# A change to a kernel

A Trainium2 kernel in Tile for eight cores. Each change is traced through the code before it is run; then its result is given, and at the end why.

## The inputs

From the reference program:

~~~python
kernel_name = 'mk_seq_preln_d1_jaxref_r8_f6f91c'
~~~

The reference program's inputs, by name, type and shape, before any split over the cores:

~~~text
L0_attn_x: bfloat16 [16, 256, 128]
L0_attn_Wd_q_w: bfloat16 [128, 64]
L0_attn_Wd_q_b: bfloat16 [64]
L0_attn_Wu_q_w: bfloat16 [64, 128]
L0_attn_Wu_q_b: bfloat16 [128]
L0_attn_Wq_r_w: bfloat16 [64, 128]
L0_attn_Wq_r_b: bfloat16 [128]
L0_attn_Wk_r_w: bfloat16 [128, 128]
L0_attn_Wk_r_b: bfloat16 [128]
L0_attn_Wd_kv_w: bfloat16 [128, 64]
L0_attn_Wd_kv_b: bfloat16 [64]
L0_attn_Wu_k_w: bfloat16 [64, 128]
L0_attn_Wu_k_b: bfloat16 [128]
L0_attn_Wu_v_w: bfloat16 [64, 128]
L0_attn_Wu_v_b: bfloat16 [128]
L0_attn_Wo_w: bfloat16 [128, 128]
L0_attn_Wo_b: bfloat16 [128]
L0_ffn_gate_w: bfloat16 [128, 24]
L0_ffn_gate_b: bfloat16 [24]
L0_ffn_w1: bfloat16 [24, 128, 512]
L0_ffn_b1: bfloat16 [24, 512]
L0_ffn_w2: bfloat16 [24, 512, 128]
L0_ffn_b2: bfloat16 [24, 128]
~~~

## The kernel

This version passes the check below.

~~~python
import numpy as np
import concourse.bass as bass
import concourse.tile as tile
from concourse import mybir
from concourse.replica_groups import get_cc_xor_peer_info
BF = mybir.dt.bfloat16
F32 = mybir.dt.float32
U32 = mybir.dt.uint32
I32 = mybir.dt.int32
F16 = mybir.dt.float16
ACT = mybir.ActivationFunctionType
ALU = mybir.AluOpType
AX = mybir.AxisListType
NE = 24
def input_shard_spec():
    return {"L0_attn_x": (("core_a", "core_b", "hbm"), None, None)}
def _tables():
    import ml_dtypes
    bf = ml_dtypes.bfloat16
    p = np.arange(128)
    ident = np.eye(128, dtype=np.float32)
    bones = (p[:, None] // 8 == p[None, :] // 8).astype(np.float32)
    sel = np.zeros((128, 128), np.float32)
    sel[p % 32 == 0, :] = 1.0
    mask = np.stack([((p // 8) % 4 == j) for j in range(4)], 1).astype(np.float32)
    pos = np.arange(256, dtype=np.float32)[:, None]
    ids = np.arange(64, dtype=np.float32)
    theta = (np.float32(10000.0) ** (-2.0 * ids) / 64).astype(np.float32)
    r = (pos * theta[None]).astype(np.float32)
    order = np.concatenate([np.arange(0, 256, 2), np.arange(1, 256, 2)])
    cos, sin = np.cos(r).T[:, order], np.sin(r).T[:, order]
    cs = np.zeros((128, 2, 256), np.float32)
    cs[0::2, 0] = cos
    cs[1::2, 0] = cos
    cs[0::2, 1] = -sin
    cs[1::2, 1] = sin
    iota = np.tile(np.arange(NE, dtype=np.float32)[None], (128, 1))
    half = np.stack([(p < 64), (p >= 64)], 1).astype(np.float32)
    f32c = np.concatenate([mask, iota, half], 1).astype(np.float32)
    lt = (p[:, None] < p[None, :]).astype(np.float32)
    ones = np.ones((128, 128), np.float32)
    le = np.where(p[:, None] < NE, np.tile(p[:, None].astype(np.float32), (1, 128)), 0.0)
    i64 = np.tile(np.arange(1, 65, dtype=np.float32)[None], (128, 1))
    i64[:, int(CAP):] = -1.0
    i256 = np.tile(np.arange(1, 257, dtype=np.float32)[None], (128, 1))
    i8 = np.tile(np.arange(8, dtype=np.float32)[None], (128, 1))
    rr = np.zeros((128, 4, 12, 4), np.float32)
    rr[:, :, :, 0] = p[:, None, None]
    rr[:, :, :, 1] = 128.0 * np.arange(4)[None, :, None]
    bfa = ident.astype(bf)
    bfc = np.concatenate([bones, lt, ones, le, i64, i256, i8, rr.reshape(128, 192), sel], 1).astype(bf)
    i512 = np.tile(np.arange(512)[None], (128, 1)).astype(np.float16)
    return bfa, bfc, f32c, cs.astype(np.float16), i512
NWARM = 7
SAFE2 = (80.0 * 12.0) ** 2
CAP = 64.0
NV = 6
def moe(nc, tc, cp, wp, d):
    I, lt, ones, le, i64, i256, i8c, half = (d[k] for k in ("I", "lt", "ones", "le", "i64", "i256", "i8c", "half"))
    Rt, cw, M12, Mk, gk, xn2, ident, i512, gates1, b1p, b2p, w1, w2, x1, mine = (d[k] for k in (
        "Rt", "cw", "M12", "Mk", "gk", "xn2", "ident", "i512", "gates1", "b1p", "b2p", "w1", "w2", "x1", "mine"))
    V, T, S, Gp = nc.vector, nc.tensor, nc.scalar, nc.gpsimd
    ENG = mybir.EngineType
    with tc.tile_pool(name="psX", bufs=2, space=bass.MemoryType.PSUM) as psX, \
            tc.tile_pool(name="psH", bufs=3, space=bass.MemoryType.PSUM) as psH, \
            tc.tile_pool(name="psY", bufs=1, space=bass.MemoryType.PSUM) as psY:
        rk1 = cp.tile([128, 4, NE], BF, name="rk1")
        nb = cp.tile([128, 2], F32, name="nb")
        nbm = cp.tile([128, 1 + NE], BF, name="nbm")
        se = cp.tile([128, 2], F32, name="se")
        ntot = cp.tile([128, 1], I32, name="ntot")
        st63 = cp.tile([128, NE], F32, name="st63")
        Eb = cp.tile([128, NV], BF, name="Eb")
        Eb2 = cp.tile([128, NV], BF, name="Eb2")
        eid = cp.tile([1, NV], I32, name="eid")
        v1 = cp.tile([128, 4, NE], F32, name="v1")
        pk = cp.tile([128, 8], F32, name="pk")
        v2 = cp.tile([128, 2, 4, NE], F32, name="v2")
        w1o = cp.tile([128, NV, 512], BF, name="w1o")
        w2o = cp.tile([128, NV, 4, 128], BF, name="w2o")
        Po = cp.tile([128, 8, 256], BF, name="Po")
        Ro = cp.tile([128, 8, 4], BF, name="Ro")
        cwT = cp.tile([128, 4, 128], BF, name="cwT")
        prc = cp.tile([128, 4, NE], F32, name="prc")
        acc = psY.tile([128, 4, 128], F32, tag="acc", name="acc")
        b1v = b1p[:].rearrange("p (f c) -> p c f", c=4)
        w1v = w1[:].rearrange("p e (f c) -> p e c f", c=4)
        w1ov = w1o[:].rearrange("p e (f c) -> p e c f", c=4)
        st = {}
        NC = 7
        R1 = 32 * (NV - 4)
        def build_P(ch):
            Pm = wp.tile([128, 4, 4, 64], BF, tag="Pm", name="Pm", bufs=3)
            st["P", ch] = Pm
            for t in range(4):
                V.tensor_tensor(Pm[:, t], i64[:, None, :].to_broadcast([128, 4, 64]), rk1[:, t, 4 * ch:4 * ch + 4, None].to_broadcast([128, 4, 64]), ALU.is_equal)
        def blocks(k):
            return (64, (2, 2), ident[:, 4 * k:4 * k + 4]) if k < 6 else (32, (4, NV - 4), Eb[:])
        def bias1(k):
            bw, pers, Eh = blocks(k)
            for G in range(2):
                per = pers[G]
                ph = psH.tile([128, per, 4, bw], F32, tag="ph", name="ph")
                st["h", k, G] = ph
                for c in range(4):
                    T.matmul(ph[:, :, c, :], b1v[:, c, :], Eh[:, G * pers[0]:G * pers[0] + per, None].to_broadcast([128, per, bw]), start=(c == 0), stop=True, skip_group_check=True)
        def gather(k):
            px = psX.tile([128, 256], F32, tag="px", name="px")
            st["pi", k] = pi = psY.tile([128, 64], F32, tag="pi", name="pi")
            if k < 6:
                Pf = st["P", k][:].rearrange("p t e r -> p t (e r)")
                for t in range(4):
                    T.matmul(px[:], xn2[:, t, :], Pf[:, t, :], start=(t == 0), stop=(t == 3))
                for G in range(2):
                    for t in range(4):
                        T.matmul(pi[:, 4 * G:4 * G + 4], Pf[:, t, G * 128:(G + 1) * 128], Rt[:, t, 2 * k + G, :], start=(t == 0), stop=(t == 3))
            else:
                for q in range(8):
                    T.matmul(px[:, 0:32 * NV], xn2[:, q % 4, :], Po[:, q, 0:32 * NV], start=(q == 0), stop=(q == 7))
                for G in range(2):
                    for q in range(8):
                        T.matmul(pi[:, 4 * G:4 * G + 3], Po[:, q, G * 128:(G + 1) * 128], Ro[:, q, 0:3], start=(q == 0), stop=(q == 7))
            xg = wp.tile([128, 256], BF, tag="xg", name="xg")
            st["x", k] = xg
            w = 256 if k < 6 else 32 * NV
            S.copy(xg[:, 0:w], px[:, 0:w])
        def info(k):
            pi = st["pi", k]
            n = 4 if k < 6 else 3
            inf = wp.tile([128, 2, 4], F32, tag="inf", name="inf")
            V.tensor_copy(inf[:, :, 0:n], pi[:, 0:8].rearrange("p (g c) -> p g c", g=2)[:, :, 0:n])
            tg = wp.tile([128, 2, 2], F32, tag="tg", name="tg")
            st["tg", k] = tg
            Gp.tensor_tensor(tg[:, 0, :], inf[:, :, 0], inf[:, :, 1], ALU.add)
            if k < 6:
                ga = wp.tile([128, 2, 2], F32, tag="ga", name="ga")
                Gp.tensor_tensor(ga[:], inf[:, :, 2:4], half[:, None, :].to_broadcast([128, 2, 2]), ALU.mult)
                Gp.tensor_tensor(tg[:, 1, :], ga[:, :, 0], ga[:, :, 1], ALU.add)
            else:
                Gp.tensor_copy(tg[:, 1, :], inf[:, :, 2])
        def mm1(k):
            bw, pers, _ = blocks(k)
            for G in range(2):
                ph, per = st["h", k, G], pers[G]
                for i in range(per):
                    for c in range(4):
                        w = w1v[:, 4 * k + G * 2 + i, c, :] if k < 6 else w1ov[:, G * 4 + i, c, :]
                        T.matmul(ph[:, i, c, :], w, st["x", k][:, G * 128 + i * bw:G * 128 + (i + 1) * bw], start=False, stop=True, skip_group_check=True)
                hT = wp.tile([128, per, 4, bw], BF, tag="hT", name="hT", bufs=4)
                S.activation(hT[:], ph[:], ACT.Gelu)
                st["g", k, G] = hT
        def mm2(k):
            bw, pers, _ = blocks(k)
            py = psY.tile([128, 2, 128], F32, tag="py", name="py")
            for G in range(2):
                for c in range(4):
                    for i in range(pers[G]):
                        w = w2[:, 4 * k + G * 2 + i, c, :] if k < 6 else w2o[:, G * 4 + i, c, :]
                        T.matmul(py[i * bw:(i + 1) * bw, G, :], st["g", k, G][:, i, c, :], w, start=(c == 0), stop=(c == 3), tile_position=(0, i * bw), skip_group_check=True)
            yb = wp.tile([128, 2, 128], BF, tag="yb", name="yb")
            st["y", k] = yb
            if k < 6:
                S.copy(yb[:], py[:])
            else:
                S.copy(yb[:, 0], py[:, 0])
                V.tensor_copy(yb[0:R1, 1], py[0:R1, 1])
        def scatter(k):
            tg = st["tg", k]
            for G in range(2):
                C = wp.tile([128, 512], BF, tag="C", name="C", bufs=4)
                V.tensor_scalar(C[:], i512[:], tg[:, 0, G:G + 1], tg[:, 1, G:G + 1], ALU.is_equal, ALU.mult)
                st["C", k, G] = C
        def combine(k):
            for G, t in [(G, t) for G in range(2) for t in range(4)]:
                n = R1 if k == NC - 1 and G else 128
                T.matmul(acc[:, t, :], st["C", k, G][0:n, t * 128:(t + 1) * 128], st["y", k][0:n, G, :], start=False, stop=True, skip_group_check=True)
        with tc.manual_schedule(engines={ENG.PE, ENG.DVE, ENG.Activation, ENG.Pool}):
            bias1(0)
            dummy = cp.tile([128, 1], F32, name="dummy")
            S.activation(dummy[:], M12[:, 3, 0:1], ACT.Gelu)
            prk = psX.tile([128, 4, NE], F32, tag="px", name="prk")
            for t in range(4):
                for u in range(t):
                    T.matmul(prk[:, t, :], ones, M12[:, u, 0:NE], start=(u == 0), stop=False)
                T.matmul(prk[:, t, :], lt, M12[:, t, 0:NE], start=(t == 0), stop=True)
            pcn = psY.tile([128, 64], F32, tag="pi", name="pcn")
            for t in range(4):
                T.matmul(pcn[:, 0:1], M12[:, t, :], ones[:, 0:1], start=(t == 0), stop=(t == 3))
            V.scalar_tensor_tensor(rk1[:], prk[:], 1.0, M12[:, :, 0:NE], ALU.add, ALU.mult)
            S.copy(prc[:], prk[:])
            build_P(0)
            V.tensor_scalar(nb[:, 0:1], pcn[:, 0:1], 1.0 / 32.0, -(CAP - 31.0) / 32.0 - 0.5 + 1.0 / 64.0, ALU.mult, ALU.add)
            gates1()
            V.tensor_scalar(nb[:, 0:1], nb[:, 0:1], 8388608.0, -8388608.0, ALU.add, ALU.add)
            gather(0)
            build_P(1)
            V.tensor_scalar(nb[:, 0:1], nb[:, 0:1], 0.0, None, ALU.max)
            V.tensor_copy(nbm[:, 0:1], nb[:, 0:1])
            V.tensor_scalar(nbm[:, 1:], lt[:, 0:NE], nb[:, 0:1], None, ALU.mult)
            info(0)
            Gp.tensor_copy(Ro[:, :, 0:2], Rt[:, :, 0, 0:2][:, None].to_broadcast([128, 2, 4, 2]))
            Gp.tensor_copy(Ro[:, :, 2], gk[:].rearrange("p k t -> p (k t)"))
            more = None
            for k in range(NC):
                mm1(k)
                if k + 1 < NC:
                    gather(k + 1)
                    if k + 2 < 6:
                        build_P(k + 2)
                    info(k + 1)
                if k == 0:
                    pst = psY.tile([128, 64], F32, tag="py", name="pst")
                    T.matmul(pst[:, 0:1], lt, nbm[:, 0:1], start=True, stop=True)
                    T.matmul(pst[:, 1:1 + NE], ones, nbm[:, 1:], start=True, stop=True)
                    T.matmul(pst[:, 32:33], ones, nbm[:, 0:1], start=True, stop=True)
                    V.tensor_copy(se[:, 0:1], pst[:, 0:1])
                    V.tensor_tensor(se[:, 1:2], pst[:, 0:1], nb[:, 0:1], ALU.add)
                    V.tensor_scalar(ntot[:], pst[:, 32:33], float(-NV), 0.0, ALU.add, ALU.max)
                    V.tensor_scalar(st63[:], pst[:, 1:1 + NE], 32.0, -(CAP - 1.0), ALU.mult, ALU.add)
                    V.tensor_scalar(Eb2[:], i8c[:, 0:NV], se[:, 1:2], None, ALU.is_lt)
                    V.scalar_tensor_tensor(Eb[:], i8c[:, 0:NV], se[:, 0:1], Eb2[:], ALU.is_ge, ALU.mult)
                scatter(k)
                if k == 0:
                    tcw = psX.tile([128, 4, 128], BF, tag="px", name="tcw")
                    for t in range(4):
                        T.transpose(tcw[:, t, :], cw[:, t, :], ident)
                    S.copy(cwT[:], tcw[:])
                    pei = psY.tile([128, 64], F32, tag="py", name="pei")
                    T.matmul(pei[:, 0:NV], le, Eb[:], start=True, stop=True)
                    V.tensor_copy(eid[:], pei[0:1, 0:NV])
                    _, vals = nc.values_load_multi_w_load_instructions(eid[0:1, :], engines=[ENG.SP], min_val=0, max_val=NE - 1,
                                                                       skip_runtime_bounds_check_because="one-hot times iota of 24 is in 0..23")
                    for z in range(NV):
                        nc.sync.dma_start(out=w1o[:, z, :], in_=I["w1"][bass.ds(vals[z], 1)].rearrange("o d f -> d (o f)"))
                        nc.sync.dma_start(out=w2o[:, z], in_=I["w2"][bass.ds(vals[z], 1)].rearrange("o (p c) d -> p (o c) d", c=4))
                    V.tensor_tensor(v1[:], prc[:], st63[:, None, :].to_broadcast([128, 4, NE]), ALU.add)
                    V.scalar_tensor_tensor(v1[:], prc[:], CAP, v1[:], ALU.is_ge, ALU.mult)
                    Gp.tensor_tensor(v2[:], Mk[:], v1[:, None].to_broadcast([128, 2, 4, NE]), ALU.mult)
                if k == 1:
                    V.tensor_reduce(pk[:], v2[:].rearrange("p k t e -> p (k t) e"), AX.X, ALU.add)
                if k in (2, 3):
                    for q in range(4 * k - 8, 4 * k - 4):
                        V.tensor_scalar(Po[:, q, :], i256, pk[:, q:q + 1], None, ALU.is_equal)
                if k:
                    mm2(k - 1)
                if k + 1 < NC:
                    bias1(k + 1)
                if k == 1:
                    for t in range(4):
                        T.matmul(acc[:, t, :], cwT[:, t, :], b2p[:], start=(t == 0), stop=True, skip_group_check=True)
                if k:
                    combine(k - 1)
            mm2(NC - 1)
            combine(NC - 1)
        _, (more,) = nc.values_load_multi_w_load_instructions(ntot[0:1, 0:1], min_val=0, max_val=64, skip_runtime_bounds_check_because="at most 1024 / 32 blocks")
        with tc.If(more > 0, preferred_fallthrough_block=False):
            V.tensor_scalar(pk[:], pk[:], -32.0 * NV, None, ALU.add)
            V.tensor_scalar(se[:], se[:], float(-NV), None, ALU.add)
            with tc.For_i(0, more):
                Pb = wp.tile([128, 8, 32], BF, tag="Pb", name="Pb")
                V.tensor_tensor(Pb[:], i256[:, None, 0:32].to_broadcast([128, 8, 32]), pk[:, :, None].to_broadcast([128, 8, 32]), ALU.is_equal)
                E = wp.tile([128, 3], F32, tag="E", name="E")
                V.tensor_scalar(E[:, 0:1], se[:, 0:1], 0.0, None, ALU.is_le)
                V.tensor_scalar(E[:, 1:2], se[:, 1:2], 0.0, None, ALU.is_gt)
                Eh = wp.tile([128, 1], BF, tag="Eh", name="Eh")
                V.tensor_tensor(Eh[:], E[:, 0:1], E[:, 1:2], ALU.mult)
                pe = psY.tile([128, 64], F32, tag="pi", name="pe")
                T.matmul(pe[:, 0:1], le, Eh[:], start=True, stop=True)
                ei = wp.tile([1, 1], I32, tag="ei", name="ei")
                V.tensor_copy(ei[:], pe[0:1, 0:1])
                _, (ev,) = nc.values_load_multi_w_load_instructions(ei[0:1, 0:1], engines=[mybir.EngineType.SP], min_val=0, max_val=NE - 1,
                                                                    skip_runtime_bounds_check_because="one-hot times iota of 24 is in 0..23")
                wa = wp.tile([128, 512], BF, tag="wa", name="wa", bufs=1)
                wb = wp.tile([128, 4, 128], BF, tag="wb", name="wb", bufs=1)
                nc.sync.dma_start(out=wa[:], in_=I["w1"][bass.ds(ev, 1)].rearrange("o d f -> d (o f)"))
                nc.sync.dma_start(out=wb[:], in_=I["w2"][bass.ds(ev, 1)].rearrange("o (p c) d -> p (o c) d", c=4))
                px = psX.tile([128, 256], F32, tag="px", name="px")
                pi = psY.tile([128, 64], F32, tag="pi", name="pi")
                for q in range(8):
                    T.matmul(px[:, 0:32], xn2[:, q % 4, :], Pb[:, q, :], start=(q == 0), stop=(q == 7))
                for q in range(8):
                    T.matmul(pi[0:32, 0:3], Pb[:, q, :], Ro[:, q, 0:3], start=(q == 0), stop=(q == 7))
                xg = wp.tile([128, 32], BF, tag="xgl", name="xg")
                V.tensor_copy(xg[:], px[:, 0:32])
                inf = wp.tile([32, 4], F32, tag="infl", name="inf")
                V.tensor_copy(inf[:, 0:3], pi[0:32, 0:3])
                V.tensor_tensor(inf[:, 0:1], inf[:, 0:1], inf[:, 1:2], ALU.add)
                ph = psH.tile([128, 4, 32], F32, tag="ph", name="ph")
                for c in range(4):
                    T.matmul(ph[:, c, :], b1p[:].rearrange("p (f c) -> p c f", c=4)[:, c, :], Eh[:].to_broadcast([128, 32]), start=(c == 0), stop=True, skip_group_check=True)
                for c in range(4):
                    T.matmul(ph[:, c, :], wa[:].rearrange("p (f c) -> p c f", c=4)[:, c, :], xg[:], start=False, stop=True, skip_group_check=True)
                hT = wp.tile([128, 4, 32], BF, tag="hTl", name="hT")
                S.activation(hT[:], ph[:], ACT.Gelu)
                py = psY.tile([128, 128], F32, tag="py", name="py")
                for c in range(4):
                    T.matmul(py[0:32, :], hT[:, c, :], wb[:, c, :], start=(c == 0), stop=(c == 3))
                yb = wp.tile([32, 128], BF, tag="ybl", name="yb")
                S.copy(yb[:], py[0:32, :])
                C = wp.tile([32, 512], BF, tag="Cl", name="C")
                V.tensor_scalar(C[:], i512[0:32, :], inf[:, 0:1], inf[:, 2:3], ALU.is_equal, ALU.mult)
                po = psX.tile([128, 4, 128], F32, tag="px", name="po")
                for t in range(4):
                    T.matmul(po[:, t, :], C[:, t * 128:(t + 1) * 128], yb[:], start=(t == 0), stop=True, skip_group_check=True)
                V.tensor_tensor(x1[:], x1[:], po[:], ALU.add)
                V.tensor_scalar(pk[:], pk[:], -32.0, None, ALU.add)
                V.tensor_scalar(se[:], se[:], -1.0, None, ALU.add)
        for b in range(2):
            V.tensor_tensor(mine[b].rearrange("p (t d) -> p t d", t=2), x1[:, 2 * b:2 * b + 2], acc[:, 2 * b:2 * b + 2], ALU.add)
def kernel(tc, ins, outs):
    nc = tc.nc
    I = {k.replace("L0_attn_", "").replace("L0_ffn_", ""): v for k, v in ins.items()}
    bfa_np, bfc_np, f32c_np, cs_np, i512_np = _tables()
    bfa_d = nc.inline_tensor(bfa_np, name="bfa")
    bfc_d = nc.inline_tensor(bfc_np, name="bfc")
    f32c_d = nc.inline_tensor(f32c_np, name="f32c")
    cs_d = nc.inline_tensor(cs_np, name="cs")
    i512_d = nc.inline_tensor(i512_np, name="i512")
    V, T, S, G = nc.vector, nc.tensor, nc.scalar, nc.gpsimd
    from contextlib import ExitStack
    with ExitStack() as st:
        cp = st.enter_context(tc.tile_pool(name="const", bufs=1))
        wp = st.enter_context(tc.tile_pool(name="work", bufs=2))
        def row(v):
            return v.rearrange("(o d) -> o d", o=1)
        WP = cp.tile([128, 4, 128], BF, name="WP")
        WC = cp.tile([128, 3, 128], BF, name="WC")
        BR = cp.tile([128, 4, 128], BF, name="BR")
        wd = cp.tile([128, 128], BF, name="wd")
        BG = cp.tile([128, 128 + NE], BF, name="BG")
        b1p = cp.tile([128, 512], BF, name="b1p")
        b2p = cp.tile([128, 128], BF, name="b2p")
        nh = cp.tile([128, 4], F32, name="nh")
        M12 = cp.tile([128, 4, 128], BF, name="M12")
        cw = cp.tile([128, 4, 128], BF, name="cw")
        vaug = cp.tile([128, 4, 16, 9], BF, name="vaug")
        V.memset(BR[:], 0.0)
        V.memset(WP[:, 2:4, :], 0.0)
        V.memset(nh[:, 0:2], -0.5)
        V.memset(nh[:, 2:4], float(np.e))
        V.memset(WP[64:128, 0, :], 0.0)
        V.memset(WC[:], 0.0)
        V.memset(M12[:], 0.0)
        for t_ in (BG, b1p, b2p):
            V.memset(t_[:], 0.0)
        V.memset(vaug[:], 1.0)
        x_sb = cp.tile([128, 2, 2, 128], BF, name="x_sb")
        ident_t = cp.tile([128, 128], BF, name="ident_sb")
        cs = cp.tile([128, 2, 256], F16, name="cs_sb")
        f32c = cp.tile([128, 6 + NE], F32, name="f32c_sb")
        bfc = cp.tile([128, bfc_np.shape[1]], BF, name="bfc_sb")
        wo = cp.tile([128, 128], BF, name="wo")
        gw = cp.tile([128, NE], BF, name="gw")
        i512 = cp.tile([128, 512], F16, name="i512_sb")
        w1 = cp.tile([128, NE, 512], BF, name="w1")
        w2 = cp.tile([128, NE, 4, 128], BF, name="w2")
        SP = nc.sync
        def brow(q, out, n):
            q.dma_start(out=out, in_=row(I[n]))
        SP.dma_start(out=x_sb[:, 0], in_=I["x"][0].rearrange("(p q) d -> p q d", q=2))
        S.dma_start(out=ident_t[:], in_=bfa_d[:, :])
        S.dma_start(out=x_sb[:, 1], in_=I["x"][1].rearrange("(p q) d -> p q d", q=2))
        SP.dma_start(out=wd[:, 0:64], in_=I["Wd_q_w"][:, :])
        S.dma_start(out=wd[:, 64:128], in_=I["Wd_kv_w"][:, :])
        brow(G, WP[0:1, 3, :], "Wk_r_b")
        brow(G, WP[0:1, 2, :], "Wq_r_b")
        brow(G, BR[0:1, 1, :], "Wu_q_b")
        SP.dma_start(out=WP[:, 1, :], in_=I["Wk_r_w"][:, :])
        S.dma_start(out=WP[0:64, 0, :], in_=I["Wq_r_w"][:, :])
        brow(SP, BR[0:1, 0, 0:64], "Wd_q_b")
        brow(S, BR[0:1, 0, 64:128], "Wd_kv_b")
        SP.dma_start(out=cs[:], in_=cs_d[:, :, :])
        S.dma_start(out=WC[0:64, 0, :], in_=I["Wu_q_w"][:, :])
        SP.dma_start(out=WC[64:128, 1, :], in_=I["Wu_k_w"][:, :])
        SP.dma_start(out=f32c[:], in_=f32c_d[:, :])
        SP.dma_start(out=WC[64:128, 2, :], in_=I["Wu_v_w"][:, :])
        SP.dma_start(out=bfc[:], in_=bfc_d[:, :])
        SP.dma_start(out=wo[:], in_=I["Wo_w"][:, :])
        SP.dma_start(out=gw[:], in_=I["gate_w"][:, :])
        SP.dma_start(out=b1p[0:NE, :], in_=I["b1"][:, :])
        SP.dma_start(out=b2p[0:NE, :], in_=I["b2"][:, :])
        SP.dma_start(out=i512[:], in_=i512_d[:, :])
        for q in range(6):
            e0 = q * 4
            SP.dma_start(out=w1[:, e0:e0 + 4, :], in_=I["w1"][e0:e0 + 4].rearrange("e d f -> d e f"))
            SP.dma_start(out=w2[:, e0:e0 + 4], in_=I["w2"][e0:e0 + 4].rearrange("e (p c) d -> p e c d", c=4))
        ident = ident_t[:]
        bones, lt, ones, le, i64, i256, i8c = (bfc[:, x:y] for x, y in ((0, 128), (128, 256), (256, 384), (384, 512), (512, 576), (576, 832), (832, 840)))
        rr = bfc[:, 840:1032].rearrange("p (t g c) -> p t g c", t=4, g=12)
        sel = bfc[:, 1032:1160]
        mask = f32c[:, 0:4]
        iota = f32c[:, 4:4 + NE]
        half = f32c[:, 4 + NE:6 + NE]
        Rt = cp.tile([128, 4, 12, 4], BF, name="Rt")
        Mk = cp.tile([128, 2, 4, NE], BF, name="Mk")
        gk = cp.tile([128, 2, 4], BF, name="gk")
        xn2 = cp.tile([128, 4, 128], BF, name="xn2")
        x1 = cp.tile([128, 4, 128], F32, name="x1")
        wsw = cp.tile([128, 4, 128], BF, name="wsw")
        bc = cp.tile([128, 9], F32, name="bc")
        x1T = cp.tile([128, 2, 2, 128], BF, name="x1T")
        gwc = cp.tile([128, 3, NE], F32, name="gwc")
        gwh = cp.tile([128, 2, NE], BF, name="gwh")
        negm = cp.tile([128, 2], F32, name="negm")
        s2 = WP[:].rearrange("p w (i two) -> p w i two", two=2)
        d2 = wsw[:].rearrange("p w (i two) -> p w i two", two=2)
        QT = cp.tile([128, 2, 256], BF, name="QT")
        KT = cp.tile([128, 2, 256], BF, name="KT")
        QM = cp.tile([128, 2, 4, 256], BF, name="QM")
        xn = cp.tile([128, 2, 2, 128], BF, name="xn")
        xnT = cp.tile([128, 2, 256], BF, name="xnT")
        ctT = cp.tile([128, 2, 256], BF, name="ctT")
        t12 = cp.tile([128, 2, 2, 2, 256], BF, name="t12")
        at = cp.tile([128, 2, 2, 4, 4, 8], BF, name="at")
        bnd = cp.tile([128, 2], F32, name="bnd")
        mv = cp.tile([128, 2, 2, 2], F32, name="mv")
        ve = cp.tile([128, 2, 2], F32, name="ve")
        vaug5 = vaug[:].rearrange("p t (g j) c -> p t g j c", j=4)
        D = bass.ds
        def ln_bn(src):
            bs = [wp.tile([128, 6], F32, tag="bs", name="bs", bufs=4) for t in range(2)]
            for t in range(2):
                V.bn_stats(bs[t][:], src(t))
            return bs
        def ln_agg(bs, w):
            for t in range(2):
                V.bn_aggr(mv[:, w, t, :], bs[t][:])
            V.tensor_scalar(ve[:, w, :], mv[:, w, :, 1], 1e-5, None, ALU.add)
        def ln_rs(w, act=False):
            rs = wp.tile([128, 2], F32, tag="rs", name="rs", bufs=4)
            if act:
                S.activation(rs[:], ve[:, w, :], ACT.Ln)
                S.activation(rs[:], rs[:], ACT.Exp, scale=-0.5)
            else:
                G.tensor_tensor(rs[:], ve[:, w, :], nh[:, 0:2], ALU.pow)
            return rs
        def ln_out(src, dst, w, rs):
            for t in range(2):
                V.tensor_scalar(dst(t), src(t), mv[:, w, t, 0:1], rs[:, t:t + 1], ALU.subtract, ALU.mult)
        ENG = mybir.EngineType
        with tc.tile_pool(name="psM", bufs=1, space=bass.MemoryType.PSUM) as psM, \
                tc.tile_pool(name="psO", bufs=1, space=bass.MemoryType.PSUM) as psO, \
                tc.tile_pool(name="psT", bufs=3, space=bass.MemoryType.PSUM) as psT:
            def m_tile(shape, dt, name):
                return psM.tile(shape, dt, tag="m", name=name)
            def acc_mm(out, l, r, start=False):
                T.matmul(out, l, r, start=start, stop=True, skip_group_check=True)
            def evac(b, out, in_, c):
                if b == 0:
                    S.activation(out, in_, ACT.Identity, bias=bc[:, c:c + 1])
                else:
                    V.tensor_scalar(out, in_, bc[:, c:c + 1], None, ALU.add)
            fr = {}
            def F_tp(b, cpy):
                tp = psO.tile([128, 2, 128], BF, tag="po", name="tp")
                for t in range(2):
                    T.transpose(tp[:, t, :], xn[:, b, t, :], ident)
                cpy(xnT[:, b], tp[:].rearrange("p a b -> p (a b)"))
            def F_ct(b, pct):
                acc_mm(pct, wd[:], xnT[:, b], start=True)
                evac(0, ctT[:, b], pct, 0)
            def rope(b, w, pr):
                for s in range(2):
                    V.scalar_tensor_tensor(t12[:, b, w, s, :], pr[:, s, :], bc[:, 1 + 2 * w + s:2 + 2 * w + s], cs[:, s, :], ALU.add, ALU.mult)
            def F_rk(b, prk):
                acc_mm(prk[:, 0, :], WP[:, 1, :], xnT[:, b], start=True)
                acc_mm(prk[:, 1, :], wsw[:, 1, :], xnT[:, b])
                rope(b, 1, prk)
            def F_rq(b, prq):
                acc_mm(prq[:, 0, :], WP[:, 0, :], ctT[:, b], start=True)
                acc_mm(prq[:, 1, :], wsw[:, 0, :], ctT[:, b])
                rope(b, 0, prq)
            def F_pk(b, pk, pq):
                acc_mm(pk, WC[:, 1, :], ctT[:, b], start=True)
                acc_mm(pq, WC[:, 0, :], ctT[:, b], start=(b == 0))
            def F_pi(b, pk):
                for s in range(2):
                    acc_mm(pk, ident, t12[:, b, 1, s, :])
                if b == 0:
                    evac(b, KT[:, b], pk, 6)
            def F_pq(b, pk, pq):
                for s in range(2):
                    acc_mm(pq, ident, t12[:, b, 0, s, :])
                if b == 0:
                    V.tensor_scalar(QM[:, b, 0, :], pq, bc[:, 5:6], mask[:, 0:1], ALU.add, ALU.mult)
                else:
                    evac(b, KT[:, b], pk, 6)
                evac(b, QT[:, b], pq, 5)
                for j in range(1 if b == 0 else 0, 4):
                    V.tensor_scalar(QM[:, b, j, :], QT[:, b], mask[:, j:j + 1], None, ALU.mult)
            def F_v(b):
                pv = m_tile([128, 2, 128], F32, "pv")
                for t in range(2):
                    acc_mm(pv[:, t, :], ctT[:, b, t * 128:(t + 1) * 128], WC[:, 2, :], start=(t == 0))
                V.tensor_copy(vaug[:, 2 * b:2 * b + 2, :, 0:8], pv[:].rearrange("p t (h d) -> p t h d", d=8))
            sqs = {}
            def squares(b):
                sqs[b] = sq = wp.tile([128, 2, 256], BF, tag="sq", name="sq")
                G.tensor_tensor(sq[:, 0, :], QT[:, b], QT[:, b], ALU.mult)
                G.tensor_tensor(sq[:, 1, :], KT[:, b], KT[:, b], ALU.mult)
            def bound(b):
                sq = sqs[b]
                pb = m_tile([128, 2, 256], F32, "pb")
                acc_mm(pb[:].rearrange("p a b -> p (a b)"), bones, sq[:].rearrange("p a b -> p (a b)"), start=True)
                mm = wp.tile([128, 2], F32, tag="mm", name="mm")
                V.tensor_reduce(mm[:], pb[:], AX.X, ALU.max)
                V.tensor_tensor(bnd[:, b:b + 1], mm[:, 0:1], mm[:, 1:2], ALU.mult)
            def st_mms(kt, qm, psts, nm=None):
                if nm is not None:
                    for g in range(4):
                        r = slice(32 * g, 32 * g + 32)
                        T.matmul(psts[g // 2][:, g % 2, :, :], sel[r, :], nm[r, None, :].to_broadcast([32, 2, 256]), start=True, stop=True, tile_position=(32 * g, 0))
                for kc in range(2):
                    for g in range(4):
                        r = slice(32 * g, 32 * g + 32)
                        T.matmul(psts[g // 2][:, g % 2, kc, :], kt[r, kc * 128:(kc + 1) * 128], qm[r, :], start=(nm is None and kc == 0), stop=True,
                                 tile_position=(32 * g, 0), skip_group_check=True)
            def st_tiles():
                return [psT.tile([128, 2, 2, 256], F32, tag="st", name="pst") for _ in range(2)]
            def exp_of(pst):
                pT = wp.tile([128, 2, 2, 256], BF, tag="pT", name="pT", bufs=6)
                S.activation(pT[:], pst[:], ACT.Exp, scale=1.0 / 12.0)
                return pT
            def pv_mms(pT, outs_, vs):
                for gi in range(2):
                    for qt in range(2):
                        for kc in range(2):
                            T.matmul(outs_(gi, qt), pT[:, gi, kc, qt * 128:(qt + 1) * 128], vs(gi, kc), start=(kc == 0), stop=(kc == 1))
            def norm(b, po):
                rec = wp.tile([128, 2, 16], F32, tag="rec", name="rec")
                V.reciprocal(rec[:], po[:, :, :, 8])
                V.tensor_tensor(at[:, b].rearrange("p q g j c -> p q (g j) c"), po[:, :, :, 0:8], rec[:, :, :, None].to_broadcast([128, 2, 16, 8]), ALU.mult)
            def T_o(b):
                ta = m_tile([128, 2, 128], BF, "ta")
                for qt in range(2):
                    T.transpose(ta[:, qt, :], at[:, D(b, 1), qt].rearrange("p o g j c -> p (o g j c)"), ident)
                aT = wp.tile([128, 2, 128], BF, tag="aT", name="aT")
                V.tensor_scalar(aT[:], ta[:], bc[:, 7:8], None, ALU.add)
                return aT
            def T_b(b, pw):
                for qt in range(2):
                    acc_mm(pw[:, qt, :], ident[:, 0:1].to_broadcast([128, 128]), BG[:, 0:128], start=(qt == 0))
                    acc_mm(pw[:, qt, :], ident, x_sb[:, D(b, 1), qt].rearrange("p o d -> p (o d)"))
            def T_bT(b, pwT, start):
                for qt in range(2):
                    acc_mm(pwT[:, qt, :], x_sb[:, D(b, 1), qt].rearrange("p o d -> p (o d)"), ident, start=(start and qt == 0))
            def T_w(b, aT, pw, pwT):
                for qt in range(2):
                    acc_mm(pw[:, qt, :], aT[:, qt, :], wo[:])
                acc_mm(pwT.rearrange("p a b -> p (a b)"), wo[:], aT[:].rearrange("p a b -> p (a b)"))
            def T_s(b, pw, pwT, act):
                bs = ln_bn(lambda t: pw[:, t, :])
                oT = x1T[:, D(b, 1)].rearrange("p o t d -> p (o t) d")
                if act:
                    S.activation(oT, pwT, ACT.Identity, bias=bc[:, 8:9])
                    S.copy(x1[:, D(2 * b, 2), :], pw)
                    ln_agg(bs, 1)
                    V.tensor_scalar(negm[:], mv[:, 1, :, 0], -1.0, None, ALU.mult)
                else:
                    ln_agg(bs, 1)
                    V.tensor_scalar(oT, pwT, bc[:, 8:9], None, ALU.add)
                    V.tensor_copy(x1[:, D(2 * b, 2), :], pw)
            def T_x(b, rs):
                ln_out(lambda t: x1[:, D(2 * b + t, 1), :].rearrange("p o d -> p (o d)"), lambda t: xn2[:, D(2 * b + t, 1), :].rearrange("p o d -> p (o d)"), 1, rs)
            def T_p(b):
                pg = m_tile([128, 2, NE], F32, "pg")
                for t in range(2):
                    for w in range(2):
                        acc_mm(pg[:, t, :], x1T[:, D(b, 1), t, :].rearrange("p o d -> p (o d)"), gwh[:, w, :], start=(t == 0 and w == 0))
                return pg
            def T_g(b, pg, rs, act):
                sl = D(2 * b, 2)
                lg = wp.tile([128, 2, NE], F32, tag="lg", name="lg")
                for t in range(2):
                    V.scalar_tensor_tensor(lg[:, t, :], pg[:, t, :], rs[:, t:t + 1], gwc[:, 2, :], ALU.mult, ALU.add)
                m8 = wp.tile([128, 2, 8], F32, tag="m8", name="m8")
                i8 = wp.tile([128, 2, 8], U32, tag="i8", name="i8")
                for t in range(2):
                    V.max(m8[:, t, :], lg[:, t, :])
                for t in range(2):
                    V.max_index(i8[:, t, :], m8[:, t, :], lg[:, t, :])
                dd = wp.tile([128, 2], F32, tag="dd", name="dd")
                V.tensor_tensor(dd[:], m8[:, :, 1], m8[:, :, 0], ALU.subtract)
                e2 = wp.tile([128, 2], F32, tag="e2", name="e2")
                if act:
                    S.activation(e2[:], dd[:], ACT.Exp)
                else:
                    G.tensor_tensor(e2[:], nh[:, 2:4], dd[:], ALU.pow)
                for k in range(2):
                    V.tensor_tensor(Mk[:, k, sl, :], iota[:, None, :].to_broadcast([128, 2, NE]), i8[:, :, k, None].to_broadcast([128, 2, NE]), ALU.is_equal)
                V.tensor_tensor(M12[:, sl, 0:NE], Mk[:, 0, sl, :], Mk[:, 1, sl, :], ALU.add)
                e2s[0] = e2
            e2s = {}
            def T_q(b):
                sl = D(2 * b, 2)
                e2 = e2s[0]
                gt = wp.tile([128, 2, 2], F32, tag="gt", name="gt")
                V.tensor_scalar(gt[:, 0, :], e2[:], 1.0, None, ALU.add)
                V.reciprocal(gt[:, 0, :], gt[:, 0, :])
                V.tensor_tensor(gt[:, 1, :], gt[:, 0, :], e2[:], ALU.mult)
                V.tensor_copy(gk[:, :, sl], gt[:])
            def T_c(b):
                sl = D(2 * b, 2)
                cw2 = wp.tile([128, 2, 2, NE], BF, tag="cw2", name="cw2")
                V.tensor_tensor(cw2[:], Mk[:, :, sl, :], gk[:, :, sl, None].to_broadcast([128, 2, 2, NE]), ALU.mult)
                V.tensor_tensor(cw[:, sl, 0:NE], cw2[:, 0], cw2[:, 1], ALU.add)
                V.tensor_copy(Rt[:, sl, :, 2:4], cw[:, sl, 0:NE].rearrange("p t (g c) -> p t g c", c=2))
            with tc.manual_schedule(engines={ENG.PE, ENG.DVE, ENG.Activation, ENG.Pool}):
                S.preload_act_table_set("natural_log_exp_and_others")
                stA, stB, stC = (psT.tile([128, 2, 2, 256], F32, tag="st", name="pr") for _ in range(3))
                pct = psO.tile([128, 256], F32, tag="po", name="pct")
                for _ in range(NWARM):
                    acc_mm(stB[:, 0].rearrange("p a b -> p (a b)"), M12[:, 0, :], M12[:].rearrange("p a b -> p (a b)"), start=True)
                def x_of(b):
                    return lambda t: x_sb[:, b, t, :]
                ln_agg(ln_bn(x_of(0)), 0)
                ln_out(x_of(0), lambda t: xn[:, 0, t, :], 0, ln_rs(0))
                brow(G, BR[0:1, 2, :], "Wu_k_b")
                for w in range(2):
                    V.tensor_copy(d2[:, :, :, w], s2[:, :, :, 1 - w])
                F_tp(0, V.tensor_copy)
                bs1 = ln_bn(x_of(1))
                pb_ = stC[:, 1, 0, :]
                cols = ((BR, 0), (WP, 2), (wsw, 2), (WP, 3), (wsw, 3), (BR, 1), (BR, 2), (BR, 3), (BG, 0))
                def col_mm(out, c):
                    src = cols[c][0][:, cols[c][1], :] if c < 8 else BG[:, 0:128]
                    acc_mm(out, src, ident[:, 0:1], start=True)
                for c in range(5):
                    col_mm(pb_[:, c:c + 1], c)
                V.tensor_copy(bc[:, 0:5], pb_[:, 0:5])
                pct = m_tile([128, 256], F32, "pct")
                F_ct(0, pct[:])
                F_rk(0, stA[:, 0])
                ln_agg(bs1, 0)
                rs1 = ln_rs(0)
                F_rq(0, stB[:, 0])
                ln_out(x_of(1), lambda t: xn[:, 1, t, :], 0, rs1)
                pb2 = stA[:, 1, 0, :]
                for c in (5, 6):
                    col_mm(pb2[:, c:c + 1], c)
                V.tensor_copy(bc[:, 5:7], pb2[:, 5:7])
                pq0 = m_tile([128, 256], F32, "pq0")
                F_pk(0, stC[:, 0, 0, :], pq0[:])
                F_pi(0, stC[:, 0, 0, :])
                F_pq(0, stC[:, 0, 0, :], pq0[:])
                F_tp(1, S.copy)
                F_ct(1, stC[:, 1, 1, :])
                brow(G, BR[0:1, 3, :], "Wu_v_b")
                brow(G, BG[0:1, 0:128], "Wo_b")
                brow(G, BG[0:1, 128:128 + NE], "gate_b")
                squares(0)
                G.tensor_copy(Rt[:], rr)
                G.memset(cw[:], 0.0)
                tiles, pTs, pos = {}, {}, {}
                def scores(p):
                    tiles[p] = st_tiles()
                    st_mms(KT[:, p // 4], QM[:, p // 4, p % 4], tiles[p])
                def pvs(p, gp):
                    b, j = p // 4, p % 4
                    if j == 0 and gp == 0:
                        pos[b] = psO.tile([128, 2, 16, 9], F32, tag="po", name="po")
                    pv_mms(pTs[p, gp], lambda gi, qt: pos[b][:, qt, 4 * (2 * gp + gi) + j, :], lambda gi, kc: vaug[:, 2 * b + kc, 4 * (2 * gp + gi) + j, :])
                scores(0)
                F_v(0)
                hold = {}
                def misc_tile():
                    hold["m"] = m_tile([128, 2, 256], F32, "pf")
                    return hold["m"]
                def verdict():
                    over = wp.tile([128, 2], BF, tag="over", name="over")
                    V.tensor_scalar(over[:], bnd[:], SAFE2, None, ALU.is_lt)
                    pf = m_tile([128, 2], F32, "pf")
                    acc_mm(pf[:], ones, over[:], start=True)
                    fs = wp.tile([1, 1], F32, tag="fs", name="fs")
                    V.tensor_reduce(fs[:], pf[0:1, :], AX.X, ALU.add)
                    V.tensor_scalar(flag[:], fs[:], -1.0, 256.0, ALU.mult, ALU.add)
                def late_consts():
                    pbv = m_tile([128, 128], F32, "pbv")
                    for c in (7, 8):
                        col_mm(pbv[:, c:c + 1], c)
                    acc_mm(pbv[:, 32:32 + NE], ones, gw[:], start=True)
                    acc_mm(pbv[:, 64:64 + NE], ident[:, 0:1].to_broadcast([128, 128]), BG[:, 128:128 + NE], start=True)
                    V.tensor_copy(bc[:, 7:9], pbv[:, 7:9])
                    V.tensor_copy(gwc[:, 2, :], pbv[:, 64:64 + NE])
                    V.scalar_tensor_tensor(gwc[:, 0, :], pbv[:, 32:32 + NE], -1.0 / 128.0, gw[:], ALU.mult, ALU.add)
                    G.tensor_copy(gwh[:, 0, :], gwc[:, 0, :])
                    G.tensor_tensor(gwh[:, 1, :], gwc[:, 0, :], gwh[:, 0, :], ALU.subtract)
                flag = cp.tile([1, 1], I32, name="flag")
                def pkq(f):
                    f(1, hold["m"][:, 1], hold["m"][:, 0])
                def rkq():
                    F_rk(1, psO.tile([128, 2, 256], F32, tag="po", name="prk1")[:])
                    F_rq(1, misc_tile()[:])
                def tail0(step):
                    pw = hold["pw"] if "pw" in hold else None
                    if step == 0:
                        hold["aT0"] = T_o(0)
                    elif step == 1:
                        hold["pw"] = m_tile([128, 4, 128], F32, "pw")
                        T_b(0, hold["pw"][:, 0:2])
                    elif step == 2:
                        T_bT(0, pw[:, 2:4], False)
                        T_w(0, hold["aT0"], pw[:, 0:2], pw[:, 2:4])
                        T_s(0, pw[:, 0:2], pw[:, 2:4], False)
                        hold["rs0"] = ln_rs(1)
                        T_x(0, hold["rs0"])
                def pre1():
                    hold["pw1"] = pw1 = psT.tile([128, 2, 4, 128], F32, tag="st", name="pw1")
                    T_b(1, pw1[:, 0, 0:2])
                    T_bT(1, pw1[:, 1, 0:2], True)
                fill = {(0, -1): rkq, (1, 0): lambda: (misc_tile(), pkq(F_pk)), (1, 1): lambda: (F_pi(1, hold["m"][:, 1]), pkq(F_pq), squares(1)),
                        (2, 1): lambda: F_v(1), (3, 0): lambda: bound(0), (3, 1): late_consts, (4, 1): lambda: bound(1), (5, 0): lambda: tail0(0), (5, 1): lambda: tail0(1),
                        (6, 0): lambda: tail0(2), (6, 1): lambda: T_g(0, T_p(0), hold["rs0"], False), (7, 0): pre1, (7, 1): verdict}
                for p in range(8):
                    pTs[p, 0] = exp_of(tiles[p][0])
                    if (p, -1) in fill:
                        fill[p, -1]()
                    if p < 7:
                        scores(p + 1)
                    if (p, 0) in fill:
                        fill[p, 0]()
                    if p > 4:
                        pvs(p - 1, 0)
                    if p:
                        pvs(p - 1, 1)
                    if p == 4:
                        norm(0, pos[0])
                    if p < 4 or p == 7:
                        pvs(p, 0)
                    pTs[p, 1] = exp_of(tiles[p][1])
                    if (p, 1) in fill:
                        fill[p, 1]()
                pvs(7, 1)
                norm(1, pos[1])
                aT = T_o(1)
                T_q(0)
                pw1 = hold["pw1"]
                T_w(1, aT, pw1[:, 0, 0:2], pw1[:, 1, 0:2])
                T_s(1, pw1[:, 0, 0:2], pw1[:, 1, 0:2], True)
            _, (unsafe,) = nc.values_load_multi_w_load_instructions(flag[0:1, 0:1], min_val=0, max_val=256, skip_runtime_bounds_check_because="a count of at most 256")
            with tc.If(unsafe > 0, preferred_fallthrough_block=False):
                with tc.For_i(0, 2) as b:
                    with tc.For_i(0, 4) as j:
                        qs = wp.tile([128, 256], BF, tag="qs", name="qs")
                        V.tensor_copy(qs[:], QM[:, D(b, 1), D(j, 1), :].rearrange("p a b c -> p (a b c)"))
                        ks = wp.tile([128, 256], BF, tag="ks", name="ks")
                        V.tensor_copy(ks[:], KT[:, D(b, 1), :].rearrange("p a c -> p (a c)"))
                        vs = wp.tile([128, 2, 4, 9], BF, tag="vs", name="vs")
                        V.tensor_copy(vs[:], vaug5[:, D(2 * b, 2), :, D(j, 1), :].rearrange("p t g o c -> p t g (o c)"))
                        mw = wp.tile([128, 2, 128], BF, tag="mw", name="mw")
                        V.memset(mw[:], 0.0)
                        for gp in range(2):
                            ps = psT.tile([128, 2, 2, 256], F32, tag="st", name="ps")
                            for qt in range(2):
                                for gi in range(2):
                                    g = 2 * gp + gi
                                    r = slice(32 * g, 32 * g + 32)
                                    T.matmul(ps[:, gi, qt, :], qs[r, qt * 128:(qt + 1) * 128], ks[r, :], start=True, stop=True, tile_position=(32 * g, 0))
                            V.tensor_reduce(mw[:].rearrange("p q (g c) -> p g q c", g=4)[:, 2 * gp:2 * gp + 2, :, 0], ps[:], AX.X, ALU.max, negate=True)
                        tm = m_tile([128, 2, 128], BF, "tm")
                        for qt in range(2):
                            T.transpose(tm[:, qt, :], mw[:, qt, :], ident)
                        nm = wp.tile([128, 256], BF, tag="nm", name="nm")
                        V.tensor_copy(nm[:], tm[:].rearrange("p a b -> p (a b)"))
                        psts = st_tiles()
                        st_mms(ks, qs, psts, nm)
                        po = psO.tile([128, 2, 4, 9], F32, tag="po", name="po")
                        for gp in range(2):
                            pv_mms(exp_of(psts[gp]), lambda gi, qt: po[:, qt, 2 * gp + gi, :], lambda gi, kc: vs[:, kc, 2 * gp + gi, :])
                        rec = wp.tile([128, 2, 4], F32, tag="recx", name="rec")
                        V.reciprocal(rec[:], po[:, :, :, 8])
                        V.tensor_tensor(at[:, D(b, 1), :, :, D(j, 1), :].rearrange("p o q g j c -> p (o q) g (j c)"), po[:, :, :, 0:8],
                                        rec[:, :, :, None].to_broadcast([128, 2, 4, 8]), ALU.mult)
                    aT = T_o(b)
                    pw = m_tile([128, 4, 128], F32, "pw")
                    T_b(b, pw[:, 0:2])
                    T_bT(b, pw[:, 2:4], False)
                    T_w(b, aT, pw[:, 0:2], pw[:, 2:4])
                    T_s(b, pw[:, 0:2], pw[:, 2:4], False)
                    V.tensor_scalar(negm[:], mv[:, 1, :, 0], -1.0, None, ALU.mult)
                    rs = ln_rs(1)
                    T_x(b, rs)
                    T_g(b, T_p(b), rs, False)
                    T_q(b)
                    T_c(b)
            with tc.manual_schedule(engines={ENG.PE, ENG.DVE, ENG.Activation, ENG.Pool}):
                rs = ln_rs(1, True)
                nmr = wp.tile([128, 2], F32, tag="nmr", name="nmr")
                G.tensor_tensor(nmr[:], negm[:], rs[:], ALU.mult)
                T_g(1, T_p(1), rs, True)
                for t in range(2):
                    S.activation(xn2[:, 2 + t, :], x1[:, 2 + t, :], ACT.Identity, bias=nmr[:, t:t + 1], scale=rs[:, t:t + 1])
                T_q(1)
                T_c(0)
        every = [cp.tile([128, 8, 256], BF, name="every%d" % b) for b in range(2)]
        for ev in every:
            G.memset(ev[:], 0.0)
        mine = [ev[:, 0, :] for ev in every]
        def gates1():
            sl = slice(2, 4)
            cw2 = wp.tile([128, 2, 2, NE], BF, tag="cw2", name="cw2")
            V.tensor_tensor(cw2[:], Mk[:, :, sl, :], gk[:, :, sl, None].to_broadcast([128, 2, 2, NE]), ALU.mult)
            V.tensor_tensor(cw[:, sl, 0:NE], cw2[:, 0], cw2[:, 1], ALU.add)
            V.tensor_copy(Rt[:, sl, :, 2:4], cw[:, sl, 0:NE].rearrange("p t (g c) -> p t g c", c=2))
        moe(nc, tc, cp, wp, dict(I=I, cw=cw, lt=lt, ones=ones, le=le, i64=i64, i256=i256, i8c=i8c, half=half, Rt=Rt, M12=M12, Mk=Mk, gk=gk, xn2=xn2,
                                 ident=ident, i512=i512, gates1=gates1, b1p=b1p, b2p=b2p, w1=w1, w2=w2, x1=x1, mine=mine))
        with tc.collective(replica_groups=[list(range(8))], shared_outs=[ev[:] for ev in every], sems=2) as cc:
            for arm in tc.SwitchCoreId([ENG.Pool]):
                rank = arm.logical % 8
                root = arm.logical - rank
                if rank:
                    to = get_cc_xor_peer_info(arm.logical, rank, node_id_4=arm.node_id_4)
                    for b in range(2):
                        cc.remote_dma(every[b][:, rank, :], mine[b], remote_sem=cc.sems[b], pid=to.peer_pid, routing_id=to.peer_routing_id, dma_engine_mask=to.peer_dma_mask)
                else:
                    cc.wait_entry_barrier(synchronizes=[ev[:] for ev in every])
                    n = sum(bin(get_cc_xor_peer_info(root + r, r, node_id_4=arm.node_id_4).peer_dma_mask).count("1") for r in range(1, 8))
                    for b in range(2):
                        cc.wait_inc(cc.sems[b], n, acquire=[every[b][:]])
        oT = outs[0][:, :, :].rearrange("(r b) (p q) d -> p b r (q d)", q=2, b=2)
        for q in range(4):
            (nc.sync, nc.scalar)[q % 2].dma_start(out=oT[:, q // 2, 4 * (q % 2):4 * (q % 2) + 4], in_=every[q // 2][:, 4 * (q % 2):4 * (q % 2) + 4, :])
~~~

## The check

Each version is built for the chip and then run in the instruction-level simulator with its race detector on. The run must end, and the outputs must be finite and agree with the reference within bounds. A version can fail by a data race, a semaphore race, a deadlock, NaN or inf, wrong values, a read of memory that it has not written, or a refusal by the build. The simulator fills memory that was never written with NaN and refuses most reads of bytes that still belong to an earlier tile. Tile gives a tile its slot at its first write; tiles of one tag take their slots in the order in which the code first writes them, while other ready work may be reordered; a deadlock over slots is found when the kernel is built.

## Change 1, to the kernel above

~~~diff
--- before.py
+++ after.py
@@ -306,7 +306,7 @@
                 V.tensor_scalar(pk[:], pk[:], -32.0, None, ALU.add)
                 V.tensor_scalar(se[:], se[:], -1.0, None, ALU.add)
         for b in range(2):
-            V.tensor_tensor(mine[b].rearrange("p (t d) -> p t d", t=2), x1[:, 2 * b:2 * b + 2], acc[:, 2 * b:2 * b + 2], ALU.add)
+            V.tensor_tensor(mine[b][:].rearrange("p o (t d) -> p (o t) d", t=2), x1[:, 2 * b:2 * b + 2], acc[:, 2 * b:2 * b + 2], ALU.add)
 def kernel(tc, ins, outs):
     nc = tc.nc
     I = {k.replace("L0_attn_", "").replace("L0_ffn_", ""): v for k, v in ins.items()}
@@ -391,6 +391,7 @@
         mask = f32c[:, 0:4]
         iota = f32c[:, 4:4 + NE]
         half = f32c[:, 4 + NE:6 + NE]
+        every = [cp.tile([128, 7, 256], BF, name="every%d" % b) for b in range(2)]
         Rt = cp.tile([128, 4, 12, 4], BF, name="Rt")
         Mk = cp.tile([128, 2, 4, NE], BF, name="Mk")
         gk = cp.tile([128, 2, 4], BF, name="gk")
@@ -685,6 +686,8 @@
                     V.scalar_tensor_tensor(gwc[:, 0, :], pbv[:, 32:32 + NE], -1.0 / 128.0, gw[:], ALU.mult, ALU.add)
                     G.tensor_copy(gwh[:, 0, :], gwc[:, 0, :])
                     G.tensor_tensor(gwh[:, 1, :], gwc[:, 0, :], gwh[:, 0, :], ALU.subtract)
+                    for ev in every:
+                        G.memset(ev[:], 0.0)
                 flag = cp.tile([1, 1], I32, name="flag")
                 def pkq(f):
                     f(1, hold["m"][:, 1], hold["m"][:, 0])
@@ -792,10 +795,7 @@
                     S.activation(xn2[:, 2 + t, :], x1[:, 2 + t, :], ACT.Identity, bias=nmr[:, t:t + 1], scale=rs[:, t:t + 1])
                 T_q(1)
                 T_c(0)
-        every = [cp.tile([128, 8, 256], BF, name="every%d" % b) for b in range(2)]
-        for ev in every:
-            G.memset(ev[:], 0.0)
-        mine = [ev[:, 0, :] for ev in every]
+        mine = [cp.tile([128, 1, 256], BF, name="mine%d" % b) for b in range(2)]
         def gates1():
             sl = slice(2, 4)
             cw2 = wp.tile([128, 2, 2, NE], BF, tag="cw2", name="cw2")
@@ -811,12 +811,15 @@
                 if rank:
                     to = get_cc_xor_peer_info(arm.logical, rank, node_id_4=arm.node_id_4)
                     for b in range(2):
-                        cc.remote_dma(every[b][:, rank, :], mine[b], remote_sem=cc.sems[b], pid=to.peer_pid, routing_id=to.peer_routing_id, dma_engine_mask=to.peer_dma_mask)
+                        cc.remote_dma(every[b][:, rank - 1, :], mine[b][:, 0, :], remote_sem=cc.sems[b], pid=to.peer_pid, routing_id=to.peer_routing_id, dma_engine_mask=to.peer_dma_mask)
                 else:
                     cc.wait_entry_barrier(synchronizes=[ev[:] for ev in every])
                     n = sum(bin(get_cc_xor_peer_info(root + r, r, node_id_4=arm.node_id_4).peer_dma_mask).count("1") for r in range(1, 8))
                     for b in range(2):
                         cc.wait_inc(cc.sems[b], n, acquire=[every[b][:]])
         oT = outs[0][:, :, :].rearrange("(r b) (p q) d -> p b r (q d)", q=2, b=2)
+        for b in range(2):
+            (nc.sync, nc.scalar)[b].dma_start(out=oT[:, b, 0:1], in_=mine[b][:])
         for q in range(4):
-            (nc.sync, nc.scalar)[q % 2].dma_start(out=oT[:, q // 2, 4 * (q % 2):4 * (q % 2) + 4], in_=every[q // 2][:, 4 * (q % 2):4 * (q % 2) + 4, :])
+            k0, k1 = ((0, 4), (4, 7))[q % 2]
+            (nc.sync, nc.scalar)[q % 2].dma_start(out=oT[:, q // 2, 1 + k0:1 + k1], in_=every[q // 2][:, k0:k1, :])
~~~

### Trace

1. The hunks, in order.
- The last add of `moe`: its output becomes `mine[b][:].rearrange("p o (t d) -> p (o t) d", t=2)`; it still reads SBUF `x1` and PSUM `acc`.
- `every` is now created before `Rt`, as two tiles [128, 7, 256] BF in pool `const`.
- `late_consts` gains two `G.memset(ev[:], 0.0)` on Pool, inside the first manual schedule.
- The old `every` tiles, their memsets and the slice `ev[:, 0, :]` go; `mine` becomes two tiles [128, 1, 256] BF.
- `cc.remote_dma` now targets slot `rank - 1` and takes `mine[b][:, 0, :]` as source.
- The output gains two DMAs from `mine`; the four from `every` cover slots 0:4 and 4:7, going to rows 1:5 and 5:8.

2. Space. Before: 2 × 8 × 256 × 2 = 8192 bytes per partition. After: 2 × 3584 + 2 × 512 = 8192. Both sizes are multiples of 128, so padding adds nothing. The names `every0`, `every1`, `mine0`, `mine1` are distinct, so with `bufs=1` each holds a slot of its own and none waits for another's release. The total is unchanged.

3. Shape of the add. `mine[b][:]` is [128, 1, 256]; `(t d)` with t=2 gives d=128, and `(o t)` gives 2, so the output is [128, 2, 128] with steps 128 and 1. `x1[:, 2 * b:2 * b + 2]` is [128, 2, 128], and so is the slice of `acc`. For b=0, tiles 0 and 1; for b=1, tiles 2 and 3. Partitions still come from dim 0. One input is in PSUM and the other in SBUF, which keeps to the Trainium skill's PSUM limit of one VectorE tensor input from PSUM. The output is bf16 in SBUF, so the PSUM rule on narrow writes does not apply.

4. Is `mine` fully written before it is read? The add covers columns 0 to 255 of all 128 partitions, for b=0 and b=1. It stands in `moe`, outside the `tc.If(more > 0...)`, so it runs on both paths. Remote DMA and output DMA come later in the trace and name the same tile, so the tracked RAW dependency orders them. Written in full.

5. Is `every` written on each core? `late_consts` is the fill at (3, 1): the loop over p from 0 to 7 reaches p=3, takes `(p, 1) in fill` and calls it once. `every` is a local of `kernel` assigned earlier, so the closure finds it. Each memset covers all 7 × 256 elements. GpSimd writing SBUF is legal, and PSUM is not touched. On a non-root core no peer writes `every`, so the last DMAs read zeros there; with slots 0..6 memset nothing is NaN.

6. Could the new place of the memsets block Pool? Their neighbours there are `G.tensor_tensor(gwh[:, 1, :], ...)` before, and next on Pool `squares`-style work is already past: after (3, 1) comes `ln_rs(1)` in `tail0(2)` at (6, 0). The memsets wait on nothing, because each is its tile's first access. The preceding `gwh` ops wait on DVE's `gwc`, and that DVE work waits on PE's `pbv` matmuls; none of these waits on the memsets. No cycle arises. The shared port with DVE can delay the one or the other, and it is a lock that is released after the instruction.

7. Removed block: which waits went with it? Formerly the memset preceded the add into `ev[:, 0, :]`, a WAW on the same tile. Now `mine` is a separate tile, so that wait has no object. The other role was that the entry handshake over `every` came after the add. With `every` memset early, readiness can be announced before `mine` is computed.

8. Does early readiness let a peer's write race? On the root the local accesses to `every` are: the memsets, the remote writes, the output reads. `shared_outs` names both tiles, so a peer's write follows the root's memset. Between the memset and the collective nothing else on the root touches these bytes: the add writes `mine`, and the unsafe branch writes `at`, `x1`, `xn2` and others. Could the slot still hold another tile then? The tag is private, so no earlier tile lived in it.

9. Slots by rank. Rank 1 writes slot 0, rank 4 writes slot 3, rank 7 writes slot 6, the last of 7. No two ranks share a slot, and none is out of bounds. Destination `every[b][:, rank - 1, :]` is [128, 256], and so is source `mine[b][:, 0, :]`. All cores build one program, so the address of `every` is the same on sender and receiver.

10. Semaphores. `n` still sums the bits of `peer_dma_mask` for r = 1..7, and each of seven senders makes one DMA per b to `cc.sems[b]`. The destination's 128 partitions and 512-byte rows are as before. The number of remote writes is unchanged, since the old rank loop also covered 1 to 7, and each b has a semaphore of its own. The root's wait acquires all of `every[b]`, which now holds exactly the bytes sent.

11. Is the root's read of `every` ordered? `acquire=[every[b][:]]` covers the tile, and the four DMAs read the tile after the switch, so Tile ties them to that wait. The root's own part now comes from `mine`, whose only writer is DVE; the DMA waits on the add, and no remote write touches it.

12. Output indices. `oT` is [128, 2, 8, 256]. For b=0, `oT[:, 0, 0:1]` is [128, 1, 256], matching `mine[0][:]`. For q=0: b 0, k 0:4, rows 1:5. For q=1: k 4:7, rows 5:8, three on each side. For q=3: b 1, rows 5:8. Rows 0, 1..4 and 5..7 make eight, each written once. Previously slot r went to row r; now slot r − 1 goes to row 1 + (r − 1) = r. The DRAM writes are disjoint, so two HWDGE queues without mutual order do no harm. Source and output dtypes are the same pair as the old DMAs from a BF tile, so no cast enters.

13. Can the read of `mine` by a remote DMA and by the output DMA conflict on a sender? Both are reads, and no write to `mine` follows. It closes.

14. Weighing. The riskiest new access is a peer's write into the root's `every` while the root is still in its MoE phase; `shared_outs=[ev[:] for ev in every]`, together with the memset as sole earlier access, closes it. How the builder places the ready signals is not printed, which leaves a small doubt. Indices, counts, space and initialisation all agree, so the forecast is a pass.

Verdict before the run: it passes the check (chance of passing: 88 in 100).

### Result

The version passed the check.

## Why change 1 passed

A near version read memory that it had not written, or went out of bounds:

~~~text
concourse.bass_interp.WorkerFailure: Worker process crashed during simulation: 3 (exit code 1), 5 (exit code 1)
Worker 3 raised RuntimeError: Attempt to read data for sbuf tensor every0_875 (id: 121) accessed memory that's uninitialized
(The other workers' errors are in this exception's `raised`, and on stderr.)
~~~

From that version to this one:

~~~diff
--- before.py
+++ after.py
@@ -392,4 +392,5 @@
         iota = f32c[:, 4:4 + NE]
         half = f32c[:, 4 + NE:6 + NE]
+        every = [cp.tile([128, 7, 256], BF, name="every%d" % b) for b in range(2)]
         Rt = cp.tile([128, 4, 12, 4], BF, name="Rt")
         Mk = cp.tile([128, 2, 4, NE], BF, name="Mk")
@@ -686,4 +687,6 @@
                     G.tensor_copy(gwh[:, 0, :], gwc[:, 0, :])
                     G.tensor_tensor(gwh[:, 1, :], gwc[:, 0, :], gwh[:, 0, :], ALU.subtract)
+                    for ev in every:
+                        G.memset(ev[:], 0.0)
                 flag = cp.tile([1, 1], I32, name="flag")
                 def pkq(f):
@@ -793,5 +796,4 @@
                 T_q(1)
                 T_c(0)
-        every = [cp.tile([128, 7, 256], BF, name="every%d" % b) for b in range(2)]
         mine = [cp.tile([128, 1, 256], BF, name="mine%d" % b) for b in range(2)]
         def gates1():
~~~

The easiest place to break was a core's read of `every` where no peer writes it. The last four DMAs, `in_=every[q // 2][:, k0:k1, :]`, stand after the switch and run on every core, while `cc.remote_dma` fills only the `every` of the core whose `rank` is 0. On the other seven cores only a local write can fill these bytes.

In the near version `every` was created after the attention part and no memset filled it. Its message names worker 3 and `every0_875` as uninitialized, and worker 5 crashed too; if the workers are numbered as the cores are, neither is a root, since neither number is a multiple of 8. The message does not name the instruction, but those DMAs are the only instructions in the code that read `every`, so the read is one of them.

`G.memset(ev[:], 0.0)` in `late_consts`, called once from `fill` at (3, 1), writes all 7 × 256 elements of both tiles on each core.

On rank 0 the memset must precede the peers' writes. It stands before the collective, and `shared_outs` names both tiles. `cc.wait_inc` holds no engine by itself; it makes this core's later reads of the tiles in `acquire=` wait for the count `n`, and the output DMAs are such reads. `mine` is filled by the add outside the `tc.If`. The rule comes from the check, which rejects unwritten reads, and from the message.

The trace in hindsight. Step 5 decided it: the memsets cover all 7 slots on every core, so non-root reads find zeros. Recounted: 8192 bytes before and after; rank r lands in slot r − 1 and output row r.

Step 6 holds. `squares(1)` at (1, 1) is past, and the `fill` calls between (3, 1) and (6, 0) hold no Pool work, so `ln_rs(1)` is next on Pool, as the step says; nothing that the `gwh` ops wait for waits on the memsets. No number there is wrong.

The doubt in step 14 over the ready signals, whose placing is not printed, is settled for the simulator only; a chip was not run.

To carry over. When an exchange buffer's initialisation is moved or its slots change, check that every core which later reads the whole buffer has all of it written, by peers' writes that it waits for or locally, including cores that no peer sends to.
